# A change to a kernel

A Trainium2 kernel in Tile for eight cores. Each change is traced through the code before it is run; then its result is given, and at the end why.

## The inputs

From the reference program:

~~~python
kernel_name = 'mk_macaron_d1_jaxref_r8_1ec511'
~~~

The reference program's inputs, by name, type and shape, before any split over the cores:

~~~text
L0_attn_x: bfloat16 [2, 512, 512]
L0_attn_norm_w: bfloat16 [512]
L0_attn_in_proj_w: bfloat16 [18560, 512]
L0_attn_conv_w: bfloat16 [10240, 4]
L0_attn_conv_b: bfloat16 [10240]
L0_attn_dt_bias: bfloat16 [128]
L0_attn_A_log: bfloat16 [128]
L0_attn_Dp: bfloat16 [128]
L0_attn_gnorm_w: bfloat16 [8192]
L0_attn_out_proj_w: bfloat16 [512, 8192]
L0_ffn_A: bfloat16 [8, 16, 512]
L0_ffn_B: bfloat16 [8, 512, 16]
L0_ffn_Wr: bfloat16 [8, 512]
L0_ffn_br: bfloat16 [8]
~~~

## The kernel

This version passes the check below.

~~~python
import ml_dtypes
import numpy as np
from concourse import bass, mybir
BF = mybir.dt.bfloat16
F16 = mybir.dt.float16
F32 = mybir.dt.float32
ACT = mybir.ActivationFunctionType
ALU = mybir.AluOpType
AX = mybir.AxisListType
GROUPS = [list(range(8))]
EPS = 1e-5
NEG = -30000.0
A_FLOOR = -75.0
NRAW = 6
NREP = 5
def input_shard_spec():
    m = ("core_a", "core_b", "hbm")
    return {
        "L0_attn_x": (None, m, None),
        "L0_attn_dt_bias": (m,),
        "L0_attn_A_log": (m,),
        "L0_attn_Dp": (m,),
        "L0_attn_gnorm_w": (m,),
        "L0_attn_out_proj_w": (None, m),
    }
def _tables():
    t = {}
    t["ident"] = np.eye(128).astype(ml_dtypes.bfloat16)
    t["idr"] = np.repeat(np.eye(32), 4, axis=0).astype(ml_dtypes.bfloat16)
    t["ident16"] = np.eye(128).astype(np.float16)
    k = np.arange(128)
    t["tri"] = (k[:, None] <= k[None, :]).astype(np.float32)
    t["mask"] = (k[None, :] >= k[:, None]).astype(ml_dtypes.bfloat16)
    mv = np.zeros((128, 16, 128), np.float16)
    for p in range(2):
        for h in range(16):
            mv[p * 16 + h, h, :] = 1
    half = np.arange(64)
    mv[64:, :, :] = np.where((k // 2)[None, :] < half[:, None], NEG, 0.0).astype(np.float16)[:, None, :]
    t["mv"] = mv.reshape(128, 2048)
    st = np.zeros((128, 128), np.float16)
    st[32:64] = 1
    st[64:] = ((k // 2)[None, :] == half[:, None]).astype(np.float16)
    t["st"] = st
    sel = np.zeros((128, 4, 64), np.float32)
    for e in range(4):
        sel[k, e, e * 16 + k % 16] = 1
    t["sel"] = sel.reshape(128, 256).astype(ml_dtypes.bfloat16)
    return t
def kernel(tc, ins, outs):
    nc = tc.nc
    x_in = ins["L0_attn_x"]
    w_in = ins["L0_attn_in_proj_w"]
    w_out = ins["L0_attn_out_proj_w"]
    out = outs[0]
    tabs = {n: nc.inline_tensor(v, name=f"tab_{n}") for n, v in _tables().items()}
    with (
        tc.sbuf_pool(name="const", bufs=1) as cp,
        tc.tile_pool(name="dram", bufs=1, space=bass.MemoryType.DRAM) as dp,
        tc.psum_pool(name="psum", bufs=2) as pp,
    ):
        def ps_mm():
            return pp.tile([128, 512], F32, tag="mm", name="mm")
        def ps_tp(dt=BF, shape=(128, 1024)):
            return pp.tile(list(shape), dt, tag="tp", name="tp")
        def ps_q():
            return pp.tile([128, 512], F32, tag="q", name="q", bufs=4)
        early = tc.sbuf_pool(name="early", bufs=1)
        ep = early.__enter__()
        x0 = cp.tile([128, 512], BF, name="x0")
        nc.sync.dma_start(out=x0[:], in_=x_in[:, :, :].rearrange("b t d -> (b t) d"))
        an = ep.tile([128, 512], BF, name="an")
        nc.sync.dma_start(out=an[:], in_=ins["L0_ffn_A"][:, :, :].rearrange("h r d -> (h r) d"))
        bnat = ep.tile([128, 4, 8, 16], BF, name="bnat")
        for q in range(4):
            nc.sync.dma_start(
                out=bnat[:, q],
                in_=ins["L0_ffn_B"][:, q * 128 : (q + 1) * 128, :].rearrange("h p r -> p h r"),
            )
        pid = nc.sync.partition_id()
        ident = cp.tile([128, 128], BF, name="ident")
        nc.scalar.dma_start(out=ident[:], in_=tabs["ident"][:, :])
        wrn = ep.tile([8, 512], BF, name="wrn")
        nc.scalar.dma_start(out=wrn[:], in_=ins["L0_ffn_Wr"][:, :])
        nc.scalar.preload_act_table_set("natural_log_exp_and_others")
        br_b = cp.tile([128, 8], BF, name="br_b")
        nc.gpsimd.dma_start(out=br_b[:], in_=ins["L0_ffn_br"][:].partition_broadcast(128))
        nwb = ep.tile([128, 512], BF, name="nwb")
        nc.gpsimd.dma_start(out=nwb[:], in_=ins["L0_attn_norm_w"][:].partition_broadcast(128))
        dtb = cp.tile([128, 16], F32, name="dtb")
        nc.gpsimd.dma_start(out=dtb[:], in_=ins["L0_attn_dt_bias"][:].partition_broadcast(128))
        alog = cp.tile([128, 16], F32, name="alog")
        nc.gpsimd.dma_start(out=alog[:], in_=ins["L0_attn_A_log"][:].partition_broadcast(128))
        wdn = ep.tile([16, 512], BF, name="wdn")
        nc.sync.dma_start(out=wdn[:], in_=w_in[bass.ds(pid * 16 + 18432, 16), :])
        wn = []
        wn78 = cp.tile([128, 4, 2, 512], BF, tag="big", name="wn78")
        def load_w(pr):
            t = wn78[:, pr - 7] if pr > 6 else ep.tile([128, 2, 512], BF, name=f"wn{pr}")
            wn.append(t)
            if pr == 0:
                nc.sync.dma_start(out=t[:, 0], in_=w_in[bass.ds(pid * 128 + 16384, 128), :])
                return nc.sync.dma_start(out=t[:, 1], in_=w_in[bass.ds(pid * 128 + 17408, 128), :])
            base = 8192 + (pr - 1) * 256 if pr < 5 else (pr - 5) * 256
            return nc.sync.dma_start(
                out=t if pr > 6 else t[:], in_=w_in[bass.ds(pid * 1024 + base, 256), :].rearrange("(j p) d -> p j d", p=128)
            )
        for pr in range(7):
            load_w(pr)
            if pr == 4:
                tri = cp.tile([128, 128], F32, name="tri")
                nc.sync.dma_start(out=tri[:], in_=tabs["tri"][:, :])
        eps = cp.tile([128, 1], F32, name="eps")
        nc.vector.memset(eps[:], EPS)
        eps2 = cp.tile([128, 1], F32, name="eps2")
        nc.vector.memset(eps2[:], EPS * EPS)
        one = cp.tile([128, 1], F32, name="one")
        nc.vector.memset(one[:], 1.0)
        onebf = cp.tile([128, 1], BF, name="onebf")
        nc.vector.memset(onebf[:], 1.0)
        ones = cp.tile([128, 128], F32, name="ones")
        nc.gpsimd.memset(ones[:], 1.0)
        onesb = cp.tile([128, 128], BF, name="onesb")
        nc.gpsimd.memset(onesb[:], 1.0)
        nident = cp.tile([128, 128], BF, name="nident")
        nc.gpsimd.tensor_scalar(out=nident[:], in0=ident[:], scalar1=-1.0, scalar2=None, op0=ALU.mult)
        zeros = cp.tile([128, 128], BF, name="zeros")
        nc.gpsimd.memset(zeros[:], 0.0)
        E = mybir.EngineType
        sched = tc.manual_schedule(engines={E.PE, E.Activation, E.DVE, E.SP})
        sched.__enter__()
        def small(shape, name, dt=F32):
            return cp.tile(shape, dt, tag=f"sm_{name}", name=name, bufs=1)
        awt = cp.tile([128, 4, 136], BF, name="awt")
        bf8 = cp.tile([128, 512], BF, name="bf8")
        def ffn_low(pl, rstd, p0, n, key=""):
            r = slice(p0, p0 + n)
            lg = small([128, 8], "lg" + key)
            nc.vector.scalar_tensor_tensor(
                out=lg[r], in0=pl[r, 128:136], scalar=rstd[r], in1=br_b[r], op0=ALU.mult, op1=ALU.add
            )
            nmx = small([128, 1], "nmx" + key)
            nc.vector.reduce_max(nmx[r], lg[r], axis=AX.X, negate=True)
            e = small([128, 8], "e" + key)
            se = small([128, 1], "se" + key)
            nc.scalar.activation(e[r], lg[r], ACT.Exp, bias=nmx[r], accum_out=se[r])
            rs = small([128, 1], "rs" + key)
            lowr = small([128, 128], "lowr" + key)
            nc.vector.tensor_scalar(out=lowr[r], in0=pl[r, 0:128], scalar1=rstd[r], scalar2=None, op0=ALU.mult)
            nc.vector.reciprocal(rs[r], se[r])
            low = small([128, 128], "low" + key, BF)
            nc.vector.scalar_tensor_tensor(
                out=low[r].rearrange("p (h r) -> p h r", h=8),
                in0=lowr[r].rearrange("p (h r) -> p h r", h=8),
                scalar=rs[r],
                in1=e[r].unsqueeze(2).to_broadcast([n, 8, 16]),
                op0=ALU.mult,
                op1=ALU.mult,
            )
            return low
        def ffn(xt, p0, n, result):
            r = slice(p0, p0 + n)
            mv2 = ln_stats([xt[r]], r)
            z = small([128, 512], "z", BF)
            nc.vector.tensor_scalar(out=z[r], in0=xt[r], scalar1=mv2[r, 0:1], scalar2=None, op0=ALU.subtract)
            rstd = rsqrt(mv2[r, 1:2], r, "rstd", bias=eps[r])
            yield
            tp = ps_tp()
            tv = tp[:, 0 : 4 * n].rearrange("p (k t) -> p k t", k=4)
            for k in range(4):
                nc.tensor.transpose(tv[:, k], z[r, k * 128 : (k + 1) * 128], ident[r, p0 : p0 + n])
            zt = small([128, 4, 128], "zt", BF)
            nc.vector.tensor_copy(zt[:, :, 0:n], tv)
            yield
            pl = ps_tp(F32, (128, 512))
            for k in range(4):
                nc.tensor.matmul(pl[r, 0:136], zt[:, k, 0:n], awt[:, k, :], start=k == 0, stop=k == 3)
            low = ffn_low(pl, rstd, p0, n)
            yield
            tp = ps_tp()
            nc.tensor.transpose(tp[:, 0:n], low[r], ident[r, p0 : p0 + n])
            lt = small([128, 128], "lt", BF)
            nc.vector.tensor_copy(lt[:, 0:n], tp[:, 0:n])
            yield
            po = ps_tp(F32, (128, 512))
            nc.tensor.matmul(po[r, :], lt[:, 0:n], bf8[:], start=True, stop=True)
            result.append(po)
        wT = cp.tile([128, 4, 2320], BF, tag="wT", name="wT")
        def w_dt():
            tp = pp.tile([128, 1024], BF, tag="q", name="wtp", bufs=4)
            for k in range(4):
                nc.tensor.transpose(tp[:, k * 16 : (k + 1) * 16], wdn[:, k * 128 : (k + 1) * 128], ident[0:16, 0:16])
            nc.scalar.copy(wT[:, :, 2304:2320], tp[:, 0:64].rearrange("p (k c) -> p k c", k=4))
        def w_pair(pr, act, later=False):
            tp = pp.tile([128, 1024], BF, tag="q", name="wtp", bufs=4)
            tv = tp[:].rearrange("p (k c) -> p k c", k=4)
            for jj in range(2):
                for k in range(4):
                    nc.tensor.transpose(
                        tv[:, k, jj * 128 : (jj + 1) * 128], wn[pr][:, jj, k * 128 : (k + 1) * 128], ident[:]
                    )
            def evac():
                (nc.scalar.copy if act else nc.vector.tensor_copy)(wT[:, :, pr * 256 : (pr + 1) * 256], tv)
            return evac if later else evac()
        woT = cp.tile([128, 8, 512], BF, name="woT")
        def w_out_pair(kk):
            tp = pp.tile([128, 1024], BF, tag="q", name="wtp", bufs=4)
            for a in range(2):
                for q in range(4):
                    nc.tensor.transpose(
                        tp[:, a * 512 + q * 128 : a * 512 + (q + 1) * 128],
                        won[:, q, (kk + a) * 128 : (kk + a + 1) * 128],
                        ident[:],
                    )
            for a in range(2):
                nc.scalar.activation(
                    woT[:, kk + a], tp[:, a * 512 : (a + 1) * 512], ACT.Copy, scale=gn[:, kk + a : kk + a + 1]
                )
        def ln_stats(parts, r, key=""):
            s6 = small([128, 2, 6], "s6" + key)[:, 0 : len(parts)]
            mv2 = small([128, 2], "mv2" + key)
            for i, part in enumerate(parts):
                nc.vector.bn_stats(s6[r, i], part)
            nc.vector.bn_aggr(mv2[r], s6[r])
            return mv2
        def rsqrt(src, r, name, **kw):
            ln = small([128, 1], "l" + name)
            rt = small([128, 1], name)
            nc.scalar.activation(ln[r], src, ACT.Ln, **kw)
            nc.scalar.activation(rt[r], ln[r], ACT.Exp, scale=-0.5)
            return rt
        full = slice(0, 128)
        mv2 = ln_stats([x0[:]], full)
        d = small([128, 512], "z", BF)
        nc.vector.tensor_scalar(out=d[:], in0=x0[:], scalar1=mv2[:, 0:1], scalar2=None, op0=ALU.subtract)
        tp = ps_tp()
        tpv = tp[:, 0:512].rearrange("p (k c) -> p k c", k=4)
        for k in range(4):
            nc.tensor.transpose(tpv[:, k], an[:, k * 128 : (k + 1) * 128], ident[:])
        nc.scalar.copy(awt[:, :, 0:128], tpv)
        rstd = rsqrt(mv2[:, 1:2], full, "rstd", bias=eps[:])
        tp = ps_tp()
        tv = tp[:, 0:512].rearrange("p (k t) -> p k t", k=4)
        for k in range(4):
            nc.tensor.transpose(tv[:, k], d[:, k * 128 : (k + 1) * 128], ident[:])
        zt = small([128, 4, 128], "zt", BF)
        nc.vector.tensor_copy(zt[:], tv)
        tp = pp.tile([128, 1024], BF, tag="mm", name="mm")
        tpv = tp[:, 0:32].rearrange("p (k c) -> p k c", k=4)
        for k in range(4):
            nc.tensor.transpose(tpv[:, k], wrn[:, k * 128 : (k + 1) * 128], ident[0:8, 0:8])
        nc.scalar.copy(awt[:, :, 128:136], tpv)
        pl = ps_tp(F32, (128, 512))
        for k in range(4):
            nc.tensor.matmul(pl[:, 0:136], zt[:, k], awt[:, k, :], start=k == 0, stop=k == 3)
        low = ffn_low(pl, rstd, 0, 128)
        tp = ps_tp()
        for q in range(4):
            nc.tensor.transpose(tp[:, q * 128 : (q + 1) * 128], bnat[:, q].rearrange("p h r -> p (h r)"), ident[:])
        nc.scalar.activation(bf8[:], tp[:, 0:512], ACT.Copy, scale=8.0)
        po = ps_mm()
        nc.tensor.matmul(po[:], ident[:], x0[:], start=True, stop=False)
        w_dt()
        tp = ps_tp()
        nc.tensor.transpose(tp[:, 0:128], low[:], ident[:])
        lt = small([128, 128], "lt", BF)
        nc.vector.tensor_copy(lt[:], tp[:, 0:128])
        nc.tensor.matmul(po[:], lt[:], bf8[:], start=False, stop=True)
        w0 = w_pair(0, True, later=True)
        mv2 = ln_stats([po[:]], full)
        h = ep.tile([128, 512], BF, name="h")
        s = rsqrt(mv2[:, 1:2], full, "s", scale=1.0 + EPS, bias=eps2[:])
        w0()
        diag = ep.tile([128, 128], BF, name="diag")
        for i in range(2):
            sl = slice(i * 256, (i + 1) * 256)
            nc.vector.scalar_tensor_tensor(
                out=h[:, sl], in0=po[:, sl], scalar=mv2[:, 0:1], in1=nwb[:, sl], op0=ALU.subtract, op1=ALU.mult
            )
            if i == 0:
                nc.vector.tensor_scalar(out=diag[:], in0=ident[:], scalar1=s[:], scalar2=None, op0=ALU.mult)
        w1 = w_pair(1, True, later=True)
        hmine = cp.tile([128, 2, 4, 64], BF, name="hmine")
        for i in range(2):
            tp = ps_tp(F32, (128, 512))
            for k in range(2):
                kk = 2 * i + k
                nc.tensor.matmul(
                    tp[:, k * 128 : (k + 1) * 128], h[:, kk * 128 : (kk + 1) * 128], diag[:], start=True, stop=True
                )
            trigger = (nc.scalar.copy if i else nc.vector.tensor_copy)(
                hmine[:, :, 2 * i : 2 * i + 2, :].rearrange("p b k t -> p k b t"),
                tp[:, 0:256].rearrange("p (k b t) -> p k b t", k=2, b=2),
            )
        w1()
        rstd = rsqrt(mv2[:, 1:2], full, "rstd", bias=eps[:])
        trigger = trigger.ins
        def after_gather(dma):
            tc.add_manual_dep(
                dma.ins,
                trigger.name,
                mybir.DependencyInfo(mybir.DependencyClass.Sync, mybir.DependencyReason.DATA),
                reason="the gather goes first on the DMA engines",
            )
        def gtab(shape, dt, name, src, rows=slice(0, 128), pool=None):
            t = (pool or cp).tile(shape, dt, name=name)
            after_gather(nc.sync.dma_start(out=t[rows], in_=src))
            return t
        sttab = gtab([128, 128], F16, "sttab", tabs["st"][:, :])
        mktab = gtab([128, 128], F16, "mktab", tabs["mv"][64:128, 0:128], slice(64, 128))
        mvboth = cp.tile([128, 2, 16, 128], F16, tag="mv", name="mvboth")
        mvs = [mvboth[:, i] for i in range(2)]
        for t in mvs:
            after_gather(nc.sync.dma_start(out=t[0:32], in_=tabs["mv"][0:32, :].rearrange("p (h i) -> p h i", h=16)))
        mvtab = gtab(
            [64, 16, 128], F16, "mvtab", tabs["mv"][0:32, :].rearrange("p (h i) -> p h i", h=16), slice(32, 64)
        )
        ident16 = gtab([128, 128], F16, "ident16", tabs["ident16"][:, :])
        st = cp.tile([128, 8, 128], F16, name="st")
        for pr in range(7, 9):
            after_gather(load_w(pr))
        hT = cp.tile([128, 2, 8, 4, 64], BF, tag="hT", name="hT")
        with tc.collective(replica_groups=GROUPS, shared_outs=[hT[:]], sems=8) as cc:
            for b in range(2):
                inc = cc.remote_dma_broadcast_einops(
                    hT[:, b], hmine[:, b], remote_sem=cc.sems[b], repeat="R p k t -> S p R k t"
                )
            for b in range(2):
                cc.wait_inc(cc.sems[b], inc, acquire=[hT[:, b]])
        rp = small([128, 1], "rp")
        nc.vector.tensor_scalar(out=rp[:], in0=rstd[:], scalar1=1.0, scalar2=None, op0=ALU.add)
        rm = small([128, 1], "rm")
        nc.vector.tensor_scalar(
            out=rm[:], in0=rstd[:], scalar1=mv2[:, 0:1], scalar2=-1.0, op0=ALU.mult, op1=ALU.mult
        )
        res = cp.tile([128, 512], F32, name="res")
        nc.vector.tensor_scalar(
            out=res[:], in0=po[:], scalar1=rp[:], scalar2=rm[:], op0=ALU.mult, op1=ALU.add
        )
        res_hi = cp.tile([128, 512], BF, name="res_hi")
        nc.gpsimd.tensor_copy(res_hi[64:128], res[64:128])
        res_lo = cp.tile([128, 512], BF, name="res_lo")
        nc.gpsimd.tensor_tensor(out=res_lo[64:128], in0=res[64:128], in1=res_hi[64:128], op=ALU.subtract)
        nega = cp.tile([128, 16], F32, name="nega")
        nc.scalar.activation(nega[:], alog[:], ACT.Exp)
        for pr in range(2, 5):
            w_pair(pr, pr % 2 == 0)
        raws = []
        for i in range(NRAW):
            t = cp.tile([128, 515], BF, name=f"raw{i}")
            nc.gpsimd.memset(t[:, 0:3], 0.0)
            raws.append(t)
        nc.gpsimd.tensor_copy(st[:], sttab[:].unsqueeze(1).to_broadcast([128, 8, 128]))
        for t in mvs:
            nc.gpsimd.tensor_copy(t[64:128], mktab[64:128].unsqueeze(1).to_broadcast([64, 16, 128]))
        def dt_chain():
            pd = ps_mm()
            for q in range(8):
                b, c = divmod(q, 4)
                for hh in range(2):
                    for k in range(4):
                        nc.tensor.matmul(
                            pd[hh * 64 : (hh + 1) * 64, q * 16 : (q + 1) * 16],
                            hT[:, b, 2 * c + hh, k, :],
                            wT[:, k, 2304:2320],
                            start=k == 0,
                            stop=k == 3,
                        )
            pdv = pd[:, 0:128].rearrange("p (q h) -> p q h", q=8)
            z = dtile("dz")
            nc.vector.tensor_tensor(out=z[:], in0=pdv, in1=dtb[:].unsqueeze(1).to_broadcast([128, 8, 16]), op=ALU.add)
            az = dtile("daz")
            nc.scalar.activation(az[:], z[:], ACT.Abs)
            nc.scalar.activation(az[:], az[:], ACT.Exp, scale=-1.0)
            nc.scalar.activation(az[:], az[:], ACT.Ln, bias=one[:])
            yield
            dtv = dtile("dtv")
            nc.vector.scalar_tensor_tensor(out=dtv[:], in0=z[:], scalar=0.0, in1=az[:], op0=ALU.max, op1=ALU.add)
            av = dtile("av")
            nc.vector.tensor_tensor(
                out=av[:], in0=dtv[:], in1=nega[:].unsqueeze(1).to_broadcast([128, 8, 16]), op=ALU.mult
            )
            nc.vector.tensor_scalar(out=av[:], in0=av[:], scalar1=-1.0, scalar2=A_FLOOR, op0=ALU.mult, op1=ALU.max)
            lndt = dtile("lndt")
            nc.vector.tensor_scalar(out=lndt[:], in0=dtv[:], scalar1=1e-18, scalar2=None, op0=ALU.max)
            nc.scalar.activation(lndt[:], lndt[:], ACT.Ln)
            yield
            pc = ps_tp(F32, (128, 512))
            avf = av[:].rearrange("p q h -> p (q h)")
            nc.tensor.matmul(pc[:, 0:128], tri[:], avf, start=True, stop=True)
            nc.tensor.matmul(pc[:, 128:256], ones[:], avf, start=True, stop=True)
            pcv = pc[:, 0:256].rearrange("p (s q h) -> p s q h", s=2, q=8)
            yield
            acs = dtile("acs")
            nc.vector.tensor_copy(acs[:], pcv[:, 0])
            jp = dtile("jp")
            nc.vector.tensor_tensor(out=jp[:], in0=lndt[:], in1=acs[:], op=ALU.subtract)
            pk = wp.tile([128, 8, 64], F16, name="pk")
            nc.vector.tensor_copy(pk[:, :, 0:16], jp[:])
            nc.vector.tensor_tensor(out=pk[:, :, 16:32], in0=jp[:], in1=pk[:, :, 0:16], op=ALU.subtract)
            nc.vector.tensor_copy(pk[:, :, 32:48], acs[:])
            nc.vector.tensor_tensor(out=pk[:, :, 48:64], in0=acs[:], in1=pk[:, :, 32:48], op=ALU.subtract)
            ei = dtile("ei", BF)
            nc.scalar.activation(ei[:], acs[:], ACT.Exp)
            nc.scalar.activation(dA[:], pcv[:, 1], ACT.Exp)
            nc.vector.tensor_tensor(out=dec[:], in0=jp[:], in1=pcv[:, 1], op=ALU.add)
            yield
            tpk = ps_tp(F16)
            for q in range(8):
                nc.tensor.transpose(tpk[0:64, q * 128 : (q + 1) * 128], pk[:, q, :], ident16[:])
            nc.scalar.copy(ipT[32:64], tpk[32:64, :].rearrange("p (q j) -> p q j", q=8))
            nc.vector.tensor_copy(st[0:32], tpk[0:32, :].rearrange("p (q j) -> p q j", q=8))
            nc.scalar.activation(dec[:], dec[:], ACT.Exp)
            tpe = ps_tp()
            for q in range(8):
                nc.tensor.transpose(tpe[0:16, q * 128 : (q + 1) * 128], ei[:, q, :], ident[:])
            eT = wp.tile([128, 16, 128], BF, tag="E", name="eT", bufs=3)[0:16, 0:8]
            yield
            nc.vector.tensor_copy(eT[:], tpe[0:16, :].rearrange("p (q j) -> p q j", q=8))
            nc.sync.dma_start(out=e_d[:, :, :].rearrange("q h i -> h q i"), in_=eT[:])
        def rhs_h(k, b):
            return hT[:, b, :, k, :]
        def in_proj(j, b, ps):
            for k in range(4):
                nc.tensor.matmul(
                    ps[:].rearrange("p (r t) -> p r t", r=8),
                    wT[:, k, j * 128 : (j + 1) * 128],
                    rhs_h(k, b),
                    start=k == 0,
                    stop=k == 3,
                )
            return ps
        raw_d = {}
        count = [0]
        def pre_conv(j, b, act=False):
            ps = in_proj(j, b, ps_mm())
            raw = raws[count[0] % NRAW]
            count[0] += 1
            (nc.scalar.copy if act else nc.vector.tensor_copy)(raw[:, 3:515], ps[:])
            d = dp.tile([32, 4, 515], BF, name=f"raw_d{j}_{b}")
            nc.sync.dma_start(out=d[:, :, :].rearrange("c g t -> g c t"), in_=raw[:])
            raw_d[j, b] = d
        reps = {}
        def load_rep(j, b):
            d = raw_d[j, b][:, :, :]
            t = wp.tile([128, 2060], BF, tag="rep", name="rep", bufs=NREP)
            nc.sync.dma_start(
                out=t[:, 0:2057], in_=bass.AP(d.tensor, d.offset, [[2060, 32], [1, 4], [1, 2057]])
            )
            reps[j, b] = t
        def conv(j, b, dst):
            ps = ps_mm()
            t = reps[j, b]
            for g in range(4):
                nc.tensor.matmul(
                    ps[g * 32 : (g + 1) * 32, :],
                    dg[:, j * 4 + g, :],
                    t[:, g * 515 : g * 515 + 512],
                    start=True,
                    stop=True,
                )
            nc.scalar.activation(dst, ps[:], ACT.Silu, bias=cb[:, j : j + 1])
        bcT = cp.tile([128, 2, 2, 512], BF, name="bcT")
        btok = cp.tile([128, 2, 3, 128], BF, name="btok")
        cbm = cp.tile([128, 2, 4, 128], BF, name="cbm")
        def bc_stage(b):
            tp = ps_tp()
            for c in range(3):
                nc.tensor.transpose(tp[:, c * 128 : (c + 1) * 128], bcT[:, b, 0, c * 128 : (c + 1) * 128], ident[:])
            nc.vector.tensor_copy(btok[:, b], tp[:, 0:384].rearrange("p (c n) -> p c n", c=3))
            ps = ps_tp(F32, (128, 512))
            for c in range(4):
                sl = slice(c * 128, (c + 1) * 128)
                nc.tensor.matmul(ps[:, sl], bcT[:, b, 0, sl], bcT[:, b, 1, sl], start=True, stop=True)
            nc.vector.tensor_tensor(
                out=cbm[:, b],
                in0=ps[:].rearrange("p (c i) -> p c i", c=4),
                in1=mask[:].unsqueeze(1).to_broadcast([128, 4, 128]),
                op=ALU.mult,
            )
        hidT = [cp.tile([128, 512], BF, name=f"hidT{j}") for j in range(8)]
        hid = [cp.tile([128, 4, 1024], BF, tag="hid0", name="hid0")]
        sg = [cp.tile([128, 8, 512], BF, tag="sg0", name="sg0")]
        def hid_tok(j, b):
            tp = ps_tp()
            for c in range(4):
                nc.tensor.transpose(tp[:, c * 128 : (c + 1) * 128], hidT[j][:, c * 128 : (c + 1) * 128], ident[:])
            nc.vector.tensor_copy(
                hid[b][:, :, j * 128 : (j + 1) * 128], tp[:, 0:512].rearrange("p (c n) -> p c n", c=4)
            )
        def gate(j, b):
            ps = in_proj(10 + j, b, ps_mm() if b else ps_q())
            nc.scalar.activation(
                sg[b][:, j].rearrange("p (t r i) -> p r t i", r=8, t=4),
                ps[:].rearrange("p (r t i) -> p r t i", r=8, t=4),
                ACT.Silu,
            )
        M = [[None] * 4, [None] * 4]
        Cs = [[None] * 4, [None] * 4]
        prev = [[[None, None] for _ in range(4)] for _ in range(2)]
        hs_of = {}
        def seg_rows(q):
            nc.vector.tensor_tensor(
                out=mvs[q % 2][32:64],
                in0=mvtab[32:64],
                in1=ipT[32:64, q].unsqueeze(1).to_broadcast([32, 16, 128]),
                op=ALU.mult,
            )
        def seg(q):
            b, c = divmod(q, 4)
            m = wp.tile([128, 16, 128], BF, tag="M", name="M", bufs=8)
            M[b][c] = m
            for n in range(4):
                ps = ps_q()
                nc.tensor.matmul(ps[:], st[:, q, :], mvs[q % 2][:, n * 4 : (n + 1) * 4, :], start=True, stop=True)
                nc.scalar.activation(m[:, n * 4 : (n + 1) * 4, :], ps[:].rearrange("p (h i) -> p h i", h=4), ACT.Exp)
        def mask_cb(b, c):
            m = M[b][c]
            nc.vector.tensor_tensor(
                out=m[:], in0=m[:], in1=cbm[:, b, c].unsqueeze(1).to_broadcast([128, 16, 128]), op=ALU.mult
            )
        def scaled_c_load(b, c):
            e = wp.tile([128, 16, 128], BF, tag="E", name="E", bufs=3)
            nc.sync.dma_start(out=e[:], in_=e_d[4 * b + c].partition_broadcast(128))
            Cs[b][c] = e
        def scaled_c(b, c, eng=None):
            e = Cs[b][c]
            (eng or nc.vector).tensor_tensor(
                out=e[:],
                in0=e[:],
                in1=bcT[:, b, 1, c * 128 : (c + 1) * 128].unsqueeze(1).to_broadcast([128, 16, 128]),
                op=ALU.mult,
            )
        def state_scale(b, c, n):
            hs = wp.tile([128, 8, 64], BF, tag="hs", name="hs", bufs=3)
            hs_of[b, c, n] = hs
            nc.gpsimd.tensor_tensor(
                out=hs[:],
                in0=hid[b][:, c, n * 512 : (n + 1) * 512].rearrange("p (h e) -> p h e", h=8),
                in1=dec[:, 4 * b + c, n * 8 : (n + 1) * 8].unsqueeze(2).to_broadcast([128, 8, 64]),
                op=ALU.mult,
            )
        def state(b, c, n):
            if c > 0:
                t = wp.tile([128, 8, 64], BF, tag="pvt", name="pvt", bufs=2)
                nc.gpsimd.tensor_tensor(
                    out=t[:],
                    in0=prev[b][c][n][:].rearrange("p (h e) -> p h e", h=8),
                    in1=dA[:, 4 * b + c, n * 8 : (n + 1) * 8].unsqueeze(2).to_broadcast([128, 8, 64]),
                    op=ALU.mult,
                )
            pv = wp.tile([128, 512], BF, tag=f"prev{n}", name="prev", bufs=3)
            ps = ps_q()
            nc.tensor.matmul(
                ps[:], btok[:, b, c], hs_of[b, c, n][:].rearrange("p h e -> p (h e)"), start=True, stop=True
            )
            if c == 0:
                nc.vector.tensor_copy(pv[:], ps[:])
            else:
                nc.vector.tensor_tensor(
                    out=pv[:], in0=ps[:], in1=t[:].rearrange("p h e -> p (h e)"), op=ALU.add
                )
            prev[b][c + 1][n] = pv
        sq = {}
        def ymix(b, j):
            y = ps_q()
            for c in range(4):
                for kind in range(2 if c else 1):
                    for hh in range(2):
                        hd = 2 * j + hh
                        o = y[hh * 64 : (hh + 1) * 64, c * 128 : (c + 1) * 128]
                        cols = slice(hd * 64, (hd + 1) * 64)
                        if kind:
                            lhs = prev[b][c][j // 4][:, (hd % 8) * 64 : (hd % 8 + 1) * 64]
                        else:
                            lhs = hid[b][:, c, cols]
                        rhs = (M[b][c], Cs[b][c])[kind]
                        nc.tensor.matmul(o, lhs, rhs[:, hd, :], start=kind == 0, stop=kind == (1 if c else 0))
            yd = wp.tile([128, 512], BF, tag="yd", name="yd", bufs=2)
            nc.vector.scalar_tensor_tensor(
                out=yd[:], in0=hidT[j][:], scalar=dcol[:, j : j + 1], in1=y[:], op0=ALU.mult, op1=ALU.add
            )
            nc.vector.tensor_tensor(
                out=sg[b][:, j].rearrange("p (t r i) -> p t r i", r=8, t=4),
                in0=yd[:].rearrange("p (r t i) -> p t r i", r=8, t=4),
                in1=sg[b][:, j].rearrange("p (t r i) -> p t r i", r=8, t=4),
                op=ALU.mult,
            )
        def square(b, j):
            t = wp.tile([128, 512], BF, tag="sq", name="sq", bufs=3)
            nc.scalar.activation(t[:], sg[b][:, j], ACT.Square)
            sq[b, j] = t
        def sumsq(b, j, pq):
            if j == 0:
                nc.tensor.matmul(pq[:, 0:4], zeros[:], zeros[:, 0:4], start=True, stop=False)
            for tt in range(4):
                nc.tensor.matmul(
                    pq[:, tt : tt + 1],
                    sq[b, j][:, tt * 128 : (tt + 1) * 128],
                    onesb[:, 0:1],
                    start=False,
                    stop=j == 7 and tt == 3,
                )
        def tok(t, j, tt):
            return t[:, j, tt * 128 : (tt + 1) * 128]
        def rms(pq):
            lr = small([128, 4], "lr")
            rr = small([128, 4], "rr")
            nc.scalar.activation(lr[:], pq[:, 0:4], ACT.Ln, scale=1.0 / 1024, bias=eps[:])
            nc.scalar.activation(rr[:], lr[:], ACT.Exp, scale=-0.5)
            return rr
        def exchange(rb, send, stream):
            with tc.collective(replica_groups=GROUPS, shared_outs=[rb], sems=1, stream=stream) as cc:
                (rs,) = cc.sems
                inc = cc.remote_dma_broadcast_einops(
                    rb, send, remote_sem=rs, rearrange="R (S i) t f -> S (R i) t f"
                )
                cc.wait_inc(rs, inc, acquire=[rb])
        def final_last(x2, ps_out):
            r = slice(0, 64)
            key = "f"
            cols = [slice(0, 256), slice(256, 512)]
            h0 = slice(0, 256)
            def residual(dst):
                for i, part in enumerate((res_hi, res_lo)):
                    for hf in range(2):
                        nc.tensor.matmul(
                            dst[hf][r, h0], ident[64:128, 64:128], part[64:128, cols[hf]], start=i == 0, stop=False
                        )
            def ranks(dst, stop):
                for hf in range(2):
                    for e in range(4):
                        nc.tensor.matmul(
                            dst[hf][r, h0],
                            sel[:, e, :],
                            rall[:, 1, e, cols[hf]],
                            start=False,
                            stop=stop and e == 3,
                        )
            residual(x2)
            yield
            ranks(x2, True)
            xo = [ps_out(), ps_out()]
            residual(xo)
            mv2 = ln_stats([x2[0][r, h0], x2[1][r, h0]], r, key)
            z = small([64, 512], "z" + key, BF)
            nc.vector.tensor_scalar(
                out=z[r, cols[0]], in0=x2[0][r, h0], scalar1=mv2[r, 0:1], scalar2=None, op0=ALU.subtract
            )
            nc.scalar.activation(z[r, cols[1]], x2[1][r, h0], ACT.Identity, bias=mv2[r, 0:1], scale=-1.0)
            rstd = rsqrt(mv2[r, 1:2], r, "rstd" + key, bias=eps[r])
            tp = ps_tp(F32, (128, 512))
            tv = tp[:, 0:256].rearrange("p (k t) -> p k t", k=4)
            for k in range(4):
                nc.tensor.matmul(
                    tv[:, k],
                    z[r, k * 128 : (k + 1) * 128],
                    (ident if k < 2 else nident)[r, r],
                    start=True,
                    stop=True,
                )
            zt = small([128, 4, 64], "zt" + key, BF)
            nc.vector.tensor_copy(zt[:], tv)
            pl = ps_tp(F32, (128, 512))
            for k in range(4):
                nc.tensor.matmul(pl[r, 0:136], zt[:, k], awt[:, k, :], start=k == 0, stop=k == 3)
            low = ffn_low(pl, rstd, 0, 64, key)
            x2 = xo
            ranks(x2, False)
            tp = ps_tp()
            nc.tensor.transpose(tp[:, 0:64], low[r], ident[r, r])
            lt = small([128, 64], "lt" + key, BF)
            nc.vector.tensor_copy(lt[:], tp[:, 0:64])
            for hf in range(2):
                nc.tensor.matmul(x2[hf][r, h0], lt[:], bf8[:, cols[hf]], start=False, stop=True)
            fs = small([64, 512], "z" + key, BF)
            nc.vector.tensor_copy(fs[:, h0], x2[0][r, h0])
            nc.scalar.copy(fs[:, cols[1]], x2[1][r, h0])
            fp = cp.tile([64, 8, 512], BF, tag="hid0", name="fp")
            with tc.collective(replica_groups=GROUPS, shared_outs=[fp[:]], sems=1, stream="f1") as cc:
                (rs,) = cc.sems
                inc = cc.remote_dma_broadcast_einops(fp[:], fs[:], remote_sem=rs, repeat="R p f -> S p R f")
                cc.wait_inc(rs, inc, acquire=[fp[:]])
            nc.sync.dma_start(out=out[1].rearrange("(r p) f -> p r f", p=64), in_=fp[:])
        x2 = res
        fsend = cp.tile([128, 512], BF, name="fsend")
        def final(b):
            r = slice(b * 64, (b + 1) * 64)
            ps = ps_tp(F32, (128, 512))
            for g in range(2):
                for e in range(2):
                    o = b * 64 + g * 32
                    nc.tensor.matmul(
                        ps[o : o + 32, :], sel[:, e, 0:32], rall[:, b, 2 * g + e, :], start=e == 0, stop=e == 1
                    )
            nc.vector.tensor_tensor(out=x2[r], in0=ps[r, :], in1=res[r], op=ALU.add)
            got = []
            yield from ffn(x2, b * 64, 64, got)
            nc.vector.tensor_tensor(out=fsend[r], in0=got[0][r, :], in1=x2[r], op=ALU.add)
            with tc.collective(replica_groups=GROUPS, shared_outs=[fin[r]], sems=1, stream="f0") as cc:
                (rs,) = cc.sems
                inc = cc.remote_dma_broadcast_einops(fin[r], fsend[r], remote_sem=rs, repeat="R p f -> S p R f")
                cc.wait_inc(rs, inc, acquire=[fin[r]])
            nc.sync.dma_start(out=out[b].rearrange("(r p) f -> p r f", p=64), in_=fin[r])
        pre_conv(0, 0)
        pre_conv(1, 0)
        w_pair(5, False)
        w_pair(6, True)
        early.__exit__(None, None, None)
        late = tc.sbuf_pool(name="late", bufs=1, reuse_waits="tile")
        wp = late.__enter__()
        def dtile(name, dt=F32):
            return wp.tile([128, 8, 16], dt, name=name)
        dA = cp.tile([128, 8, 16], F32, name="dA")
        dec = cp.tile([128, 8, 16], F32, name="dec")
        e_d = dp.tile([8, 16, 128], BF, name="e_d")
        ipT = wp.tile([64, 8, 128], F16, name="ipT")
        dtc = dt_chain()
        next(dtc)
        cwr = cp.tile([128, 40], BF, name="cwr")
        cbb = cp.tile([128, 10], BF, name="cbb")
        for off, mul, j, n in ((8192, 128, 0, 1), (9216, 128, 1, 1), (0, 1024, 2, 8)):
            rows = bass.ds(pid * mul + off, n * 128)
            nc.sync.dma_start(
                    out=cwr[:, j * 4 : (j + n) * 4],
                    in_=ins["L0_attn_conv_w"][rows, :].rearrange("(a c) i -> (c i) a", c=32),
                )
            nc.sync.dma_start(
                    out=cbb[:, j : j + n], in_=ins["L0_attn_conv_b"][rows].rearrange("(j p) -> p j", p=128)
                )
        idr = cp.tile([128, 32], BF, name="idr")
        nc.sync.dma_start(out=idr[:], in_=tabs["idr"][:, :])
        mask = cp.tile([128, 128], BF, name="mask")
        nc.sync.dma_start(out=mask[:], in_=tabs["mask"][:, :])
        gnb = cp.tile([128, 8], BF, name="gnb")
        nc.sync.dma_start(out=gnb[:], in_=ins["L0_attn_gnorm_w"][:].rearrange("(k p) -> p k", p=128))
        dcb = cp.tile([128, 8], BF, name="dcb")
        for hh in range(2):
            nc.sync.dma_start(
                    out=dcb[hh * 64 : (hh + 1) * 64, :],
                    in_=ins["L0_attn_Dp"][:].rearrange("(j t) -> t j", t=2)[hh].partition_broadcast(64),
                )
        sel = cp.tile([128, 4, 64], BF, name="sel")
        nc.sync.dma_start(out=sel[:], in_=tabs["sel"][:, :].rearrange("p (e m) -> p e m", e=4))
        dg = cp.tile([128, 40, 32], BF, name="dg")
        nc.gpsimd.tensor_tensor(
            out=dg[:],
            in0=idr[:].unsqueeze(1).to_broadcast([128, 40, 32]),
            in1=cwr[:].unsqueeze(2).to_broadcast([128, 40, 32]),
            op=ALU.mult,
        )
        cb = cp.tile([128, 10], F32, name="cb")
        nc.gpsimd.tensor_copy(cb[:], cbb[:])
        gn = cp.tile([128, 8], F32, name="gn")
        nc.gpsimd.tensor_copy(gn[:], gnb[:])
        dcol = cp.tile([128, 8], F32, name="dcol")
        nc.gpsimd.tensor_copy(dcol[:], dcb[:])
        pre_conv(0, 1)
        next(dtc)
        pre_conv(1, 1)
        w7 = w_pair(7, True, later=True)
        w8 = w_pair(8, True, later=True)
        next(dtc)
        next(dtc)
        load_rep(0, 0)
        pre_conv(2, 0)
        next(dtc)
        load_rep(1, 0)
        seg_rows(0)
        pre_conv(3, 0)
        for _ in dtc:
            pass
        w7()
        w8()
        pre_conv(4, 0)
        pre_conv(5, 0)
        won = cp.tile([128, 4, 1024], BF, tag="big", name="won")
        nc.sync.dma_start(out=won[:], in_=w_out[:, :].rearrange("(q p) k -> p q k", p=128))
        load_rep(0, 1)
        load_rep(1, 1)
        for q in range(8):
            if q < 7:
                seg_rows(q + 1)
            seg(q)
            pre_conv(*((6 + q, 0) if q < 4 else (q - 2, 1)))
            if q == 1:
                for c in range(1, 4):
                    scaled_c_load(0, c)
        load_rep(2, 0)
        load_rep(3, 0)
        nc.scalar.preload_act_table_set("silu_and_others")
        gate(0, 0)
        gate(1, 0)
        conv(0, 0, bcT[:, 0, 0])
        conv(1, 0, bcT[:, 0, 1])
        load_rep(4, 0)
        load_rep(5, 0)
        gate(2, 0)
        bc_stage(0)
        conv(0, 1, bcT[:, 1, 0])
        conv(1, 1, bcT[:, 1, 1])
        load_rep(6, 0)
        load_rep(7, 0)
        gate(3, 0)
        bc_stage(1)
        for j in range(8):
            conv(2 + j, 0, hidT[j][:])
            if j < 6:
                load_rep(*((8 + j, 0) if j < 2 else (j, 1)))
            if j < 4:
                gate(4 + j, 0)
            else:
                pre_conv(j + 2, 1, act=True)
            if j:
                hid_tok(j - 1, 0)
            if j == 4:
                for c in range(3):
                    state_scale(0, c, 0)
            if j >= 5:
                state(0, j - 5, 0)
            if j % 2 == 0:
                mask_cb(0, j // 2)
            elif j < 6:
                scaled_c(0, (j + 1) // 2)
        hid_tok(7, 0)
        for c in range(3):
            state_scale(0, c, 1)
        w_out_pair(0)
        w_out_pair(2)
        w_out_pair(4)
        w_out_pair(6)
        hid.append(cp.tile([128, 4, 1024], BF, tag="big", name="hid1"))
        sg.append(cp.tile([128, 8, 512], BF, tag="mv", name="sg1"))
        pq = ps_q()
        for j in range(9):
            if 1 <= j <= 3:
                state(0, j - 1, 1)
            if j < 8:
                ymix(0, j)
                gate(j, 1)
                conv(2 + j, 1, hidT[j][:])
                if j < 4:
                    load_rep(6 + j, 1)
            if j:
                hid_tok(j - 1, 1)
            if j < 8:
                square(0, j)
            if j % 2 == 1:
                mask_cb(1, j // 2)
            if j == 4:
                for c in range(3):
                    state_scale(1, c, 0)
            if j >= 6:
                state(1, j - 6, 0)
            if 0 < j < 8:
                sumsq(0, j - 1, pq)
        nc.scalar.preload_act_table_set("natural_log_exp_and_others")
        for c in range(3):
            state_scale(1, c, 1)
        for c in range(1, 4):
            scaled_c_load(1, c)
        rall = cp.tile([128, 2, 4, 512], BF, tag="wT", name="rall")
        fin = cp.tile([128, 8, 512], BF, tag="hT", name="fin")
        send = wp.tile([128, 2060], BF, tag="rep", name="send", bufs=NREP)
        sendv = send[:, 0:2048].rearrange("p (t f) -> p t f", t=4)
        for tt in range(4):
            ps = ps_mm()
            for j in range(8):
                nc.tensor.matmul(ps[:], tok(sg[0], j, tt), woT[:, j, :], start=j == 0, stop=j == 7)
            if tt == 0:
                sumsq(0, 7, pq)
                rr = rms(pq)
            nc.scalar.activation(sendv[:, tt], ps[:], ACT.Copy, scale=rr[:, tt : tt + 1])
            if tt == 0:
                scaled_c(1, 1)
                scaled_c(1, 2)
            else:
                state(1, tt - 1, 1)
            if tt == 1:
                scaled_c(1, 3)
            if tt == 2:
                ymix(1, 0)
        exchange(rall[:, 0], sendv, "a0")
        square(1, 0)
        fin0 = final(0)
        acc = [ps_mm(), ps_mm(), ps_q()]
        pq = ps_q()
        def out_step(j):
            for tt in range(3):
                nc.tensor.matmul(acc[tt][:], tok(sg[1], j, tt), woT[:, j, :], start=j == 0, stop=j == 7)
            sumsq(1, j, pq)
        for j in range(8):
            if j:
                ymix(1, j)
                square(1, j)
            if j in (3, 5, 6):
                next(fin0)
            if j > 1:
                out_step(j - 2)
        out_step(6)
        next(fin0)
        out_step(7)
        for _ in fin0:
            pass
        rr = rms(pq)
        last = [ps_q(), ps_q()]
        for j in range(8):
            for hf in range(2):
                nc.tensor.matmul(
                    last[hf][:, 0:256],
                    tok(sg[1], j, 3),
                    woT[:, j, hf * 256 : (hf + 1) * 256],
                    start=j == 0,
                    stop=j == 7,
                )
        send = wp.tile([128, 2060], BF, tag="rep", name="send", bufs=NREP)
        sendv = send[:, 0:2048].rearrange("p (t f) -> p t f", t=4)
        parts = [(acc[0][:], sendv[:, 0], 0), (acc[1][:], sendv[:, 1], 1), (acc[2][:], sendv[:, 2], 2)]
        parts += [(last[hf][:, 0:256], sendv[:, 3, hf * 256 : (hf + 1) * 256], 3) for hf in range(2)]
        for i, (src, dst, tt) in enumerate(parts):
            if i in (1, 3):
                nc.vector.tensor_scalar(out=dst, in0=src, scalar1=rr[:, tt : tt + 1], scalar2=None, op0=ALU.mult)
            else:
                nc.scalar.activation(dst, src, ACT.Copy, scale=rr[:, tt : tt + 1])
        exchange(rall[:, 1], sendv, "a1")
        for _ in final_last([ps_mm(), ps_mm()], ps_q):
            pass
        sched.__exit__(None, None, None)
        late.__exit__(None, None, None)
~~~

## The check

Each version is built for the chip and then run in the instruction-level simulator with its race detector on. The run must end, and the outputs must be finite and agree with the reference within bounds. A version can fail by a data race, a semaphore race, a deadlock, NaN or inf, wrong values, a read of memory that it has not written, or a refusal by the build. The simulator fills memory that was never written with NaN and refuses most reads of bytes that still belong to an earlier tile. Tile gives a tile its slot at its first write; tiles of one tag take their slots in the order in which the code first writes them, while other ready work may be reordered; a deadlock over slots is found when the kernel is built. The race detector takes semaphore waits and drains, with what follows from them, as order. Queue order serves between TensorE's matmuls and transposes, except in the row-tile case below; on another engine it does not order a compute instruction's write after an earlier compute instruction's read, whatever the distance. It also counts as data races, when nothing orders them, two engines on one PSUM bank and 32-partition quadrant, reads included; two matmuls from different row tiles of one tiling mode into one bank and quadrant; and two Pool instructions in which different Q7 cores both read or both write the same 16 partitions, the cores being counted from each operand's start partition. A wait on an engine's compute instruction covers its earlier compute instructions. Most reads of SBUF or PSUM bytes last written under another tensor's name are refused, padding included.

## Change 1, to the kernel above

~~~diff
--- before.py
+++ after.py
@@ -170,7 +170,7 @@
             for k in range(4):
                 nc.tensor.transpose(tv[:, k], z[r, k * 128 : (k + 1) * 128], ident[r, p0 : p0 + n])
             zt = small([128, 4, 128], "zt", BF)
-            nc.vector.tensor_copy(zt[:, :, 0:n], tv)
+            nc.scalar.copy(zt[:, :, 0:n], tv)
             yield
             pl = ps_tp(F32, (128, 512))
             for k in range(4):
@@ -213,9 +213,11 @@
                         ident[:],
                     )
             for a in range(2):
-                nc.scalar.activation(
-                    woT[:, kk + a], tp[:, a * 512 : (a + 1) * 512], ACT.Copy, scale=gn[:, kk + a : kk + a + 1]
-                )
+                src, gsc = tp[:, a * 512 : (a + 1) * 512], gn[:, kk + a : kk + a + 1]
+                if kk < 4:
+                    nc.scalar.activation(woT[:, kk + a], src, ACT.Copy, scale=gsc)
+                else:
+                    nc.vector.tensor_scalar(out=woT[:, kk + a], in0=src, scalar1=gsc, scalar2=None, op0=ALU.mult)
         def ln_stats(parts, r, key=""):
             s6 = small([128, 2, 6], "s6" + key)[:, 0 : len(parts)]
             mv2 = small([128, 2], "mv2" + key)
@@ -270,15 +272,14 @@
         mv2 = ln_stats([po[:]], full)
         h = ep.tile([128, 512], BF, name="h")
         s = rsqrt(mv2[:, 1:2], full, "s", scale=1.0 + EPS, bias=eps2[:])
+        diag = ep.tile([128, 128], BF, name="diag")
+        nc.scalar.activation(diag[:], ident[:], ACT.Copy, scale=s[:])
         w0()
-        diag = ep.tile([128, 128], BF, name="diag")
         for i in range(2):
             sl = slice(i * 256, (i + 1) * 256)
             nc.vector.scalar_tensor_tensor(
                 out=h[:, sl], in0=po[:, sl], scalar=mv2[:, 0:1], in1=nwb[:, sl], op0=ALU.subtract, op1=ALU.mult
             )
-            if i == 0:
-                nc.vector.tensor_scalar(out=diag[:], in0=ident[:], scalar1=s[:], scalar2=None, op0=ALU.mult)
         w1 = w_pair(1, True, later=True)
         hmine = cp.tile([128, 2, 4, 64], BF, name="hmine")
         for i in range(2):
@@ -293,7 +294,11 @@
                 tp[:, 0:256].rearrange("p (k b t) -> p k b t", k=2, b=2),
             )
         w1()
+        w_pair(2, False)
+        w_pair(3, False)
         rstd = rsqrt(mv2[:, 1:2], full, "rstd", bias=eps[:])
+        w_pair(4, True)
+        w_pair(5, False)
         trigger = trigger.ins
         def after_gather(dma):
             tc.add_manual_dep(
@@ -343,8 +348,6 @@
         nc.gpsimd.tensor_tensor(out=res_lo[64:128], in0=res[64:128], in1=res_hi[64:128], op=ALU.subtract)
         nega = cp.tile([128, 16], F32, name="nega")
         nc.scalar.activation(nega[:], alog[:], ACT.Exp)
-        for pr in range(2, 5):
-            w_pair(pr, pr % 2 == 0)
         raws = []
         for i in range(NRAW):
             t = cp.tile([128, 515], BF, name=f"raw{i}")
@@ -405,15 +408,19 @@
             nc.scalar.activation(dA[:], pcv[:, 1], ACT.Exp)
             nc.vector.tensor_tensor(out=dec[:], in0=jp[:], in1=pcv[:, 1], op=ALU.add)
             yield
-            tpk = ps_tp(F16)
-            for q in range(8):
-                nc.tensor.transpose(tpk[0:64, q * 128 : (q + 1) * 128], pk[:, q, :], ident16[:])
-            nc.scalar.copy(ipT[32:64], tpk[32:64, :].rearrange("p (q j) -> p q j", q=8))
-            nc.vector.tensor_copy(st[0:32], tpk[0:32, :].rearrange("p (q j) -> p q j", q=8))
-            nc.scalar.activation(dec[:], dec[:], ACT.Exp)
             tpe = ps_tp()
             for q in range(8):
                 nc.tensor.transpose(tpe[0:16, q * 128 : (q + 1) * 128], ei[:, q, :], ident[:])
+            tpk = [pp.tile([128, 1024], F16, tag="q", name="tpk", bufs=4) for _ in range(2)]
+            for q in range(8):
+                nc.tensor.transpose(tpk[q // 4][0:64, (q % 4) * 128 : (q % 4 + 1) * 128], pk[:, q, :], ident16[:])
+            for i in range(2):
+                sl = slice(i * 4, i * 4 + 4)
+                nc.scalar.copy(ipT[32:64, sl], tpk[i][32:64, 0:512].rearrange("p (q j) -> p q j", q=4))
+            for i in (1, 0):
+                sl = slice(i * 4, i * 4 + 4)
+                nc.vector.tensor_copy(st[0:32, sl], tpk[i][0:32, 0:512].rearrange("p (q j) -> p q j", q=4))
+            nc.scalar.activation(dec[:], dec[:], ACT.Exp)
             eT = wp.tile([128, 16, 128], BF, tag="E", name="eT", bufs=3)[0:16, 0:8]
             yield
             nc.vector.tensor_copy(eT[:], tpe[0:16, :].rearrange("p (q j) -> p q j", q=8))
@@ -704,7 +711,6 @@
             nc.sync.dma_start(out=out[b].rearrange("(r p) f -> p r f", p=64), in_=fin[r])
         pre_conv(0, 0)
         pre_conv(1, 0)
-        w_pair(5, False)
         w_pair(6, True)
         early.__exit__(None, None, None)
         late = tc.sbuf_pool(name="late", bufs=1, reuse_waits="tile")
@@ -764,16 +770,16 @@
         next(dtc)
         load_rep(0, 0)
         pre_conv(2, 0)
+        pre_conv(3, 0, act=True)
         next(dtc)
         load_rep(1, 0)
         seg_rows(0)
-        pre_conv(3, 0)
+        pre_conv(4, 0)
+        w7()
+        w8()
+        pre_conv(5, 0)
         for _ in dtc:
             pass
-        w7()
-        w8()
-        pre_conv(4, 0)
-        pre_conv(5, 0)
         won = cp.tile([128, 4, 1024], BF, tag="big", name="won")
         nc.sync.dma_start(out=won[:], in_=w_out[:, :].rearrange("(q p) k -> p q k", p=128))
         load_rep(0, 1)
@@ -825,10 +831,6 @@
         hid_tok(7, 0)
         for c in range(3):
             state_scale(0, c, 1)
-        w_out_pair(0)
-        w_out_pair(2)
-        w_out_pair(4)
-        w_out_pair(6)
         hid.append(cp.tile([128, 4, 1024], BF, tag="big", name="hid1"))
         sg.append(cp.tile([128, 8, 512], BF, tag="mv", name="sg1"))
         pq = ps_q()
@@ -841,6 +843,7 @@
                 conv(2 + j, 1, hidT[j][:])
                 if j < 4:
                     load_rep(6 + j, 1)
+                    w_out_pair(2 * j)
             if j:
                 hid_tok(j - 1, 1)
             if j < 8:
@@ -893,10 +896,12 @@
             if j:
                 ymix(1, j)
                 square(1, j)
-            if j in (3, 5, 6):
+            if j in (5, 6):
                 next(fin0)
             if j > 1:
                 out_step(j - 2)
+            if j == 3:
+                next(fin0)
         out_step(6)
         next(fin0)
         out_step(7)
~~~

### Trace

1. The diff, hunk by hunk.
 - `ffn`: the `zt` evacuation goes from DVE to ACT (PSUM tag "tp", SBUF `zt`).
 - `w_out_pair`: pairs with kk >= 4 evacuate on DVE by `tensor_scalar` with `gn`; kk < 4 stay on ACT.
 - `diag` is built on ACT, ahead of `w0()`.
 - `w_pair(2)` to `w_pair(5)` move before the gather; the old loop and the old `w_pair(5, False)` go (tag "q", `wT`).
 - `dt_chain`: `tpe` comes first, and `tpk` becomes two tag "q" tiles, with half copies into `ipT` and `st`.
 - `pre_conv(3, 0, act=True)`, `w7()`, `w8()`, `pre_conv(4, 0)` and `pre_conv(5, 0)` change place around `dtc`.
 - The four `w_out_pair` calls leave the spot before `hid.append(...)` and enter the j loop as `w_out_pair(2 * j)` for j < 4 (`won` in tag "big", tag "q", `woT`).
 - The first `next(fin0)` goes from before to after `out_step(1)` at j = 3.

2. `zt` on ACT. `nc.scalar.copy(zt[:, :, 0:n], tv)` reads bf16 PSUM and writes SBUF. The Trainium skill's PSUM page allows ScalarE reads of any dtype at element alignment. The matmul that reads `zt` follows in code and Tile adds the wait. Closed.

3. `w_out_pair` on DVE. `tensor_scalar` has one PSUM input, and a [128,1] F32 scalar `gn` in SBUF, written by `nc.gpsimd.tensor_copy(gn[:], gnb[:])` well before. Both halves of one `tp` are read by one engine. Legal. The fact to carry on is that kk = 4 and kk = 6 now need DVE to release their "q" slot.

4. `diag` on ACT. `s` comes from `rsqrt`, also on ACT, and Tile orders the read after the write. `ident` is loaded. `diag` is read by the `hmine` matmuls later. The slot for `w0` in "q" is held a little longer, and `w_dt` plus `w_pair(0)` use two of four. Closed.

5. Early `w_pair(2..5)`. `wn[2]` to `wn[5]` are filled by `for pr in range(7): load_w(pr)`, before this point and without `after_gather`. Do they wait on the trigger? No, only the later loads do. Each evacuates immediately, so four "q" slots suffice. `early` closes after `w_pair(6, True)`, still after all reads. Closed.

6. `dt_chain` slots. The yields are: 1 after Ln of `az`, 2 after Ln of `lndt`, 3 after `pc`, 4 after `dec`, 5 after `tpe` and `tpk`. The `next` calls before `pre_conv(2, 0)` number four, so the fifth, after `pre_conv(3, 0, act=True)`, emits `tpe` and `tpk`. Held in "q" at that time are the unevacuated tiles of `w7` and `w8`, two slots; `tpk` takes the other two. `ps_tp` has two slots: `pc` is released by step 4's reads, so `tpe` fits. The `tpk` evacuations on ACT and DVE need only PE results. `w7()` and `w8()` follow on ACT. The next "q" users are the `seg(0)` tiles, after these copies in every queue. Each tile is [128,1024] F16, 2 KiB, one bank. `ipT` rows 32:64 are fully written by two halves before `seg_rows(0)`, and `st` rows 0:32 likewise before `seg`. Closed.

7. Raw slots. In order the `raws` uses are (0,0), (1,0), (0,1), (1,1), (2,0), (3,0), then (4,0) reuses `raw0` after its DMA. The order of calls is unchanged, only the engine of (3,0). Tile orders the reuse. `w7`/`w8` read `wn78` before `won` takes tag "big". Closed.

8. `w_out_pair` inside the loop. `won` is `cp.tile([128, 4, 1024], BF, tag="big", name="won")` and `hid1` is `cp.tile([128, 4, 1024], BF, tag="big", name="hid1")`, in a pool with `bufs=1`. They share one slot. `hid1` gets it at its first write, which needs every reader of `won` finished. Where is that first write? In `hid_tok(j - 1, 1)` at j = 1: the DVE `tensor_copy` into `hid[1][:, :, 0:128]`.
 Reads of `won` by trip:
 - j = 0: `w_out_pair(0)`, no `hid_tok`.
 - j = 1: `w_out_pair(2)`, then `hid_tok(0, 1)`, the first write of `hid1`.
 - j = 2: `w_out_pair(4)` reads `won`.
 - j = 3: `w_out_pair(6)` reads `won`.
 So two sets of transposes read the old tile after the new one must take its only slot.

9. Can the DVE copy simply wait until PE reaches j = 3? The block runs under `tc.manual_schedule(engines={E.PE, E.Activation, E.DVE, E.SP})`, so DVE keeps code order and stands at the `hid_tok(0, 1)` copy. The "q" slots, four in all, in order of first write after that: `pq` at j = 1 (`sumsq(0, 0, pq)`, live until `rms`), then at j = 2 the `state(0, 1, 1)` tile, the `ymix(0, 2)` tile and the `w_out_pair(4)` tile. Earlier "q" tiles are released by DVE and ACT work ahead of the blocked copy.
 The next "q" tile is `state(0, 2, 1)` at j = 3. It needs one of the four. `pq` is not done. The state tile is released by a DVE `tensor_tensor`, the `ymix` tile by DVE `scalar_tensor_tensor`, and the kk = 4 tile by DVE `tensor_scalar`; all come after the blocked copy in DVE order.
 PE thus stops before `w_out_pair(6)`, which holds the last reads of `won`.

10. Cycle: DVE `hid_tok(0, 1)` waits for the release of `won`; that waits for PE `w_out_pair(6)`; that stands behind PE `state(0, 2, 1)`, which waits for a "q" slot freed by DVE instructions behind `hid_tok(0, 1)`. Had kk = 4 stayed on ACT, `ymix(0, 3)` would still meet the same shortage. If the allocator instead takes tiles strictly in code order, the slot of `hid1` can only be given when later `won` readers are placed, which is the same cycle. In the version before, all four calls preceded `hid_tok`, so `won` was finished first.

11. `fin0` shift. The first `next(fin0)` still runs before those at j = 5 and 6, so the number of advances stays the same: three in the loop, one after `out_step(6)`, then the drain loop. `acc` and `pq` hold separate slots from "tp". Nothing fails here before step 10 is met.

12. Weighing: the other hunks close by slots, legal operands and writers ahead of readers. The shared single slot of "big" fails on every schedule that keeps code order, and is met when slots are allotted at the build. The forecast is a deadlock over slots between `hid1` and the remaining reads of `won`.

Verdict before the run: it deadlocks (chance of passing: 3 in 100).

### Result

The version deadlocked.

~~~text
concourse.bass_interp.DeadlockException: Deadlock detected!
Tile rall_1554 (needed by I-1933, InstRemoteDMABroadcastHostgenTriggerAnt from kernel.py::620) is waiting for a slot of tag 'wT' of pool 'const' (bufs=1); all of that tag's slots are held by wT_169.
Tile fin_1555 (needed by I-1899, InstRemoteDMABroadcastHostgenTriggerAnt from kernel.py::707) is waiting for a slot of tag 'hT' of pool 'const' (bufs=1); all of that tag's slots are held by hT_337.
Tile fp_2011 (needed by I-2013, InstRemoteDMABroadcastHostgenTriggerAnt from kernel.py::687) is waiting for a slot of tag 'hid0' of pool 'const' (bufs=1); all of that tag's slots are held by hid0_383.
Tile hid1_1111 (needed by I-1211, InstTensorCopy from kernel.py::495) is waiting for a slot of tag 'big' of pool 'const' (bufs=1); all of that tag's slots are held by won_642.
Tile q_1284 (needed by I-1285, InstMatmult from kernel.py::561) is waiting for a slot of tag 'q' (without tag= or offset=, a tile's tag is its name) of pool 'psum' (bufs=4); all of that tag's slots are held by q_1113, q_1223, q_1226, wtp_1258.
Tile E_1548 (needed by I-1549, InstDMACopy from kernel.py::531) is waiting for a slot of tag 'E' (without tag= or offset=, a tile's tag is its name) of pool 'late' (bufs=3); all of that tag's slots are held by E_692, E_694, E_696.
If the tiles on a line above must be live at the same time, raise bufs= for their tag or give some of them another tag.
Core 0, ins I-1214, InstTensorTensor from kernel.py::526 deadlocked waiting for instruction I-1211, InstTensorCopy from kernel.py::495 to start in instruction I-1214
Core 0, ins I-1225, InstTensorTensor from kernel.py::567 deadlocked waiting for instruction I-1214, InstTensorTensor from kernel.py::526 to start in instruction I-1225
Core 0, ins I-1242, InstTensorScalarPtr from kernel.py::587 deadlocked waiting for instruction I-1225, InstTensorTensor from kernel.py::567 to start in instruction I-1242
[cut]
~~~

## Trying a fix

Steps 8 to 10 hold: hid1_1111 waits in I-1211 for the 'big' slot of won_642, while q_1284, needed by I-1285, finds q_1113, q_1223, q_1226 and wtp_1258 holding 'q'. All reads of won must precede hid_tok(0, 1); two pairs on each of trips 0 and 1 do that.

~~~diff
--- before.py
+++ after.py
@@ -844,5 +844,7 @@
                 if j < 4:
                     load_rep(6 + j, 1)
-                    w_out_pair(2 * j)
+                if j < 2:
+                    w_out_pair(4 * j)
+                    w_out_pair(4 * j + 2)
             if j:
                 hid_tok(j - 1, 1)
~~~

Pairs 0 and 2 run at j = 0, pairs 4 and 6 at j = 1, before the first write of hid1. Every "q" tile they wait on is evacuated by ACT or DVE work ahead of that write, and pq is first written only afterwards. From j = 2 the slot use is as in the passing kernel. The rest risk is a hidden fault in the moved dt_chain, w_pair or fin0 calls, whose slots and reads recount cleanly. Chance of passing: 88 in 100.

The patched version passed the check.

The run confirms that the build now finds slots for all tiles and that the outputs agree; it was not run on a chip. The patch cures the fault for the check. Placing all reads of `won` before `hid_tok(0, 1)` is enough, but the try's "must" is stricter than the rule: a read placed later in the code would also do if PE could reach it without DVE work behind that copy. It gives up part of the spreading: the four pairs now fall on trips 0 and 1 instead of 0 to 3, though they stay inside the loop. The other hunks passed together with it, and no run tested one alone.

## Why change 1 failed

Tile can hand over the only slot of a `bufs=1` tag when the last read of the old tile is able to run without work that stands behind the new tile's first write. Here the last read is not able to: `won` and `hid1` share the one slot of `tag="big"`, `tc.manual_schedule` keeps code order on PE and DVE, and PE stops before `w_out_pair(6)` at `state(0, 2, 1)`, which waits for a "q" slot freed by DVE instructions behind `hid_tok(0, 1)`. Before the change, all four `w_out_pair` calls stood before `hid.append(...)`, ahead of each write of `hid1`.

On a chip. The build stops while the instructions are being ordered, so no program exists and nothing reaches a chip.

The trace in hindsight. The forecast was right, and steps 8 to 10 decided it.

Step 10 has one false aside: "Had kk = 4 stayed on ACT, `ymix(0, 3)` would still meet the same shortage". On ACT those copies would stand behind the `conv(4, 1, hidT[2][:])` activation, which rewrites `hidT[2]` and must wait for the DVE read of it in `ymix(0, 2)`. The slot stays held, so `state(0, 2, 1)` is still the first to find none (not run).

Step 10's alternative allocator was a guess, and was not needed. Step 6's "need only PE results" leaves out that the DVE copies into `st[0:32]` must also follow the Pool write `nc.gpsimd.tensor_copy(st[:], ...)`; nothing turned on it, in the failing version or in the patched version.

To carry over. When a change moves reads of a tile to a later place, find the next tile of the same tag in a `bufs=1` pool and check that its first write still comes after the last moved read. If it does not, follow the engines held in code order and count the slots the reader's engine needs before it gets to that read.
